# A change to a kernel

A Trainium2 kernel in Tile for eight cores. Each change is traced through the code before it is run; then its result is given, and at the end why.

## The inputs

From the reference program:

~~~python
kernel_name = 'mk_decoder_postln_d1_seqx_r2_33f22c'
~~~

The reference program's inputs, by name, type and shape, before any split over the cores:

~~~text
x: bfloat16 [8, 100, 512]
ctx_1024: bfloat16 [8, 722, 512]
L0_attn_key: bfloat16 [1024, 4, 512]
L0_attn_value: bfloat16 [1024, 4, 512]
L0_attn_u_w: bfloat16 [1024, 512]
L0_attn_u_b: bfloat16 [1024]
L0_attn_v_w: bfloat16 [1024, 512]
L0_attn_v_b: bfloat16 [1024]
L0_attn_o_w: bfloat16 [512, 1024]
L0_attn_o_b: bfloat16 [512]
L0_attn_pos: bfloat16 [8, 1023]
L0_attn_zero: bfloat16 [8, 1]
L0_attn_neg: bfloat16 [8, 1023]
L0_xattn_Wq: bfloat16 [512, 512]
L0_xattn_bq: bfloat16 [512]
L0_xattn_Wk: bfloat16 [512, 512]
L0_xattn_bk: bfloat16 [512]
L0_xattn_Wv: bfloat16 [512, 512]
L0_xattn_bv: bfloat16 [512]
L0_xattn_Wo: bfloat16 [512, 512]
L0_xattn_bo: bfloat16 [512]
L0_ffn_W1: bfloat16 [8, 2048, 512]
L0_ffn_W2: bfloat16 [8, 512, 2048]
L0_ffn_Wr: bfloat16 [8, 512]
~~~

## The kernel

This version passes the check below.

~~~python
from concourse import mybir
import concourse.bass as bass
C = ("core_a", "core_b", "hbm")
AF = mybir.ActivationFunctionType
OP = mybir.AluOpType
AX = mybir.AxisListType
ET = mybir.EngineType
BF = mybir.dt.bfloat16
F32 = mybir.dt.float32
GROUPS = [list(range(8))]
def input_shard_spec():
    return {
        "ctx_1024": (C, None, None),
        "L0_attn_u_w": (C, None),
        "L0_attn_u_b": (C,),
        "L0_attn_v_w": (C, None),
        "L0_attn_v_b": (C,),
        "L0_attn_o_w": (None, C),
        "L0_attn_pos": (C, None),
        "L0_attn_zero": (C, None),
        "L0_attn_neg": (C, None),
        "L0_xattn_Wq": (("core_a", "core_b"), "hbm"),
        "L0_xattn_Wk": (("core_a", "core_b"), "hbm"),
        "L0_xattn_Wv": (("core_a", "core_b"), "hbm"),
        "L0_ffn_W1": (C, None, None),
        "L0_ffn_W2": (C, None, None),
    }
def kernel(tc, ins, outs):
    nc = tc.nc
    out = outs[0]
    x = ins["x"]
    NB = 256
    EXPLN = "natural_log_exp_and_others"
    SILU = "silu_and_others"
    SYNC = mybir.DependencyInfo(mybir.DependencyClass.Sync, mybir.DependencyReason.DATA)
    with (
        tc.sbuf_pool(name="sb", bufs=1) as sb,
        tc.psum_pool(name="pa", bufs=5) as pa,
        tc.psum_pool(name="pt", bufs=3) as pt,
        tc.manual_schedule(engines={ET.PE, ET.Activation, ET.DVE}),
    ):
        V, S, G, T = nc.vector, nc.scalar, nc.gpsimd, nc.tensor
        def psA():
            return pa.tile([128, 512], F32, name="A", tag="A")
        def psF():
            return pt.tile([128, 512], F32, name="T", tag="T")
        def psT():
            return pt.tile([128, 1024], BF, name="T", tag="T")
        def mm(o, lhsT, rhs, start, stop, **kw):
            return T.matmul(o, lhsT=lhsT, rhs=rhs, start=start, stop=stop, skip_group_check=True, **kw)
        pid = nc.sync.partition_id()
        xt = sb.tile([128, 7, 512], BF, name="xt", tag="xt")
        def load_x(g0, g1):
            nc.sync.dma_start(out=xt[:, g0:g1, :], in_=x[:, 0:96, :].rearrange("n (b g) d -> b n g d", g=6)[:, :, g0:g1, :])
        uvw = sb.tile([128, 2, 512], BF, name="uvw")
        load_x(0, 2)
        nc.sync.dma_start(out=uvw[:, 0, :], in_=ins["L0_attn_u_w"][:, :])
        nc.sync.dma_start(out=uvw[:, 1, :], in_=ins["L0_attn_v_w"][:, :])
        load_x(2, 4)
        load_x(4, 6)
        nc.sync.dma_start(out=xt[0:32, 6, :], in_=x[:, 96:100, :].rearrange("n b d -> b n d"))
        wm = sb.tile([128, 3, 256], BF, name="wm")
        for i, k in enumerate("kvq"):
            nc.sync.dma_start(out=wm[:, i, :], in_=ins["L0_xattn_W" + k][:, :])
        ow = sb.tile([128, 4, 128], BF, name="ow")
        nc.sync.dma_start(out=ow[:], in_=ins["L0_attn_o_w"][:, :].rearrange("(t p) f -> p t f", p=128))
        ctx = sb.tile([100, 512], BF, name="ctx")
        nc.sync.dma_start(out=ctx[:], in_=ins["ctx_1024"][0, 0:100, :])
        xr = sb.tile([100, 512], BF, name="xr")
        nc.sync.dma_start(out=xr[:], in_=x[bass.ds(pid, 1), :, :].rearrange("o b d -> (o b) d"))
        rows = sb.tile([1, 5, 512], BF, name="rows")
        for i, k in enumerate(["L0_attn_o_b", "L0_xattn_bq", "L0_xattn_bk", "L0_xattn_bv", "L0_xattn_bo"]):
            nc.sync.dma_start(out=rows[0:1, i, :], in_=ins[k][:].unsqueeze(0))
        wr = sb.tile([8, 512], BF, name="wr")
        nc.sync.dma_start(out=wr[:], in_=ins["L0_ffn_Wr"][:, :])
        won = sb.tile([128, 4, 512], BF, name="won", tag="won")
        nc.sync.dma_start(out=won[:], in_=ins["L0_xattn_Wo"][:, :].rearrange("(t p) d -> p t d", p=128))
        w1 = sb.tile([128, 16, 512], BF, name="w1")
        w2 = sb.tile([128, 4, 2048], BF, name="w2")
        w1v = ins["L0_ffn_W1"][0].rearrange("(t p) d -> p t d", p=128)
        w2v = ins["L0_ffn_W2"][0].rearrange("(t p) f -> p t f", p=128)
        nc.sync.dma_start(out=w1[:, 0:4, :], in_=w1v[:, 0:4, :])
        idn = sb.tile([128, 128], BF, name="idn")
        G.memset(idn[:], 0.0)
        G.affine_select(out=idn[:], in_=idn[:], compare_op=OP.not_equal, fill=1.0, base=0,
                        pattern=[[-1, 128]], channel_multiplier=1)
        hk = sb.tile([64, 8, 8], BF, name="hk")
        G.memset(hk[:], 0.0)
        G.affine_select(out=hk[0:8], in_=hk[0:8], compare_op=OP.not_equal, fill=1.0, base=0,
                        pattern=[[1, 8], [-1, 8]], channel_multiplier=1)
        G.affine_select(out=hk[32:39], in_=hk[32:39], compare_op=OP.not_equal, fill=1.0, base=1,
                        pattern=[[-1, 8], [1, 8]], channel_multiplier=1)
        sel = sb.tile([64, 8, 16, 8], BF, name="sel")
        s8 = sb.tile([64, 8, 8], BF, name="s8")
        G.memset(s8[:], 0.0)
        G.affine_select(out=s8[:], in_=s8[:], compare_op=OP.not_equal, fill=1.0, base=0,
                        pattern=[[1, 8], [-1, 8]], channel_multiplier=0)
        tcol = sb.tile([64, 1], BF, name="tcol")
        V.memset(tcol[:], 0.0)
        G.dma_start(out=tcol[0:1, :], in_=ins["L0_attn_zero"][:, :])
        G.dma_start(out=tcol[1:8, :], in_=ins["L0_attn_pos"][0:1, 0:7].rearrange("o k -> k o"))
        G.dma_start(out=tcol[32:39, :], in_=ins["L0_attn_neg"][0:1, 0:7].rearrange("o k -> k o"))
        ubv = sb.tile([1, 256], BF, name="ubv")
        G.dma_start(out=ubv[:, 0:128], in_=ins["L0_attn_u_b"][:].unsqueeze(0))
        G.dma_start(out=ubv[:, 128:256], in_=ins["L0_attn_v_b"][:].unsqueeze(0))
        bm = sb.tile([128, 16, 8], BF, name="bm")
        G.memset(bm[:], 1.0)
        G.affine_select(out=bm[:], in_=bm[:], compare_op=OP.is_ge, fill=0.0, base=0,
                        pattern=[[-8, 16], [0, 8]], channel_multiplier=1)
        G.affine_select(out=bm[:], in_=bm[:], compare_op=OP.is_ge, fill=0.0, base=7,
                        pattern=[[8, 16], [0, 8]], channel_multiplier=-1)
        ones = sb.tile([128, 512], BF, name="ones")
        V.memset(ones[:], 1.0)
        eps = sb.tile([128, 2], F32, name="eps")
        V.memset(eps[:, 0:1], 1e-5)
        V.memset(eps[:, 1:2], 0.0)
        I100 = idn[0:100, 0:100]
        def warm(k, n=512):
            p = psA()
            for i in range(k):
                mm(p[:, 0:n], ones[:, 0:128], ones[:, 0:n], i == 0, i == k - 1)
        def bankA():
            return pa.tile([128, 1024], BF, name="A", tag="A")
        w1T = sb.tile([128, 64, 128], BF, name="w1T")
        w2T = sb.tile([128, 16, 512], BF, name="w2T")
        wtask = [0]
        def fill_pe(alloc=None, g=None):
            if g is None:
                g = wtask[0]
                wtask[0] += 1
            p = alloc() if alloc else psT()
            for i in range(8):
                f, k = 2 * (g % 8) + i // 4, i % 4
                src = w1[:, f, k * 128:(k + 1) * 128] if g < 8 else w2[:, k, f * 128:(f + 1) * 128]
                T.transpose(p[:, i * 128:(i + 1) * 128], src, idn[:])
            return g, p
        def fill_out(gp, eng):
            g, p = gp
            if g < 8:
                d = w1T[:, 8 * g:8 * g + 8, :].rearrange("p a b -> p (a b)")
            else:
                d = w2T[:, 2 * g - 16:2 * g - 14, :].rearrange("p a b -> p (a b)")
            if eng is S:
                S.copy(d, p[:])
            else:
                V.tensor_copy(d, p[:])
        def fill(eng, alloc=None):
            fill_out(fill_pe(alloc), eng)
        S.preload_act_table_set(EXPLN)
        warm(5)
        ss = sb.tile([128, 7], F32, name="ss")
        V.memset(ss[:], 1.0)
        rms = sb.tile([128, 7], F32, name="rms")
        rr = sb.tile([128, 7], F32, name="rr")
        rb = sb.tile([128, 7], BF, name="rb")
        xT = sb.tile([128, 7, 4, 128], BF, name="xT", tag="xT")
        uvT = sb.tile([128, 4, 2, 128], BF, name="uvT", tag="uvT")
        wmT = sb.tile([128, 768], BF, name="wmT")
        MT = [128] * 6 + [32]
        def sumsq(g, eng):
            m = MT[g]
            sq = sb.tile([128, 512], BF, name=f"sq{g % 4}")
            if eng is S:
                S.activation(out=sq[0:m], in_=xt[0:m, g, :], func=AF.Square, accum_out=ss[0:m, g:g + 1])
            else:
                V.scalar_tensor_tensor(out=sq[0:m], in0=xt[0:m, g, :], scalar=1.0, in1=xt[0:m, g, :],
                                       op0=OP.mult, op1=OP.mult, accum_out=ss[0:m, g:g + 1])
        def xtr(a):
            p = psT()
            n = 0
            for g in range(a, min(a + 2, 7)):
                m = MT[g]
                for k in range(4):
                    T.transpose(p[:, n:n + m], xt[0:m, g, k * 128:(k + 1) * 128], idn[0:m, 0:m])
                    n += m
            if a < 6:
                V.tensor_copy(xT[:, a:a + 2, :, :].rearrange("p a b c -> p (a b c)"), p[:])
            else:
                V.tensor_copy(xT[:, 6, :, 0:32], p[:, 0:128].rearrange("p (a b) -> p a b", a=4))
        puv = []
        def uv(g):
            m = MT[g]
            if g % 2 == 0:
                puv.append(psA())
            c = (g % 2) * 256
            for k in range(4):
                mm(puv[-1][0:m, c:c + 256], xT[:, g, k, 0:m], uvT[:, k, :, :], k == 0 and g % 2 == 0, False)
        V.tensor_copy(sel[:], s8[:].unsqueeze(2).to_broadcast([64, 8, 16, 8]))
        sumsq(0, S)
        xtr(0)
        p = psT()
        for w in range(2):
            for k in range(4):
                T.transpose(p[:, k * 256 + w * 128:k * 256 + w * 128 + 128], uvw[:, w, k * 128:(k + 1) * 128], idn[:])
        sumsq(1, S)
        V.tensor_copy(uvT[:].rearrange("p a b c -> p (a b c)"), p[:])
        sumsq(2, S)
        xtr(2)
        sumsq(3, S)
        sumsq(4, S)
        sumsq(6, S)
        sumsq(5, S)
        uv(0)
        xtr(4)
        uv(1)
        xtr(6)
        pw = psT()
        for a in range(3):
            for k in range(2):
                T.transpose(pw[:, (a * 2 + k) * 128:(a * 2 + k + 1) * 128], wm[:, a, k * 128:(k + 1) * 128], idn[:])
        uv(2)
        S.activation(out=rms[:], in_=ss[:], func=AF.Ln, bias=eps[:, 1:2], scale=1.0 / 512)
        S.activation(out=rms[:], in_=rms[:], func=AF.Exp, scale=0.5)
        S.preload_act_table_set(SILU)
        hkt = sb.tile([64, 8, 8], BF, name="hkt")
        tcf = sb.tile([64, 1], F32, name="tcf")
        V.tensor_copy(tcf[:], tcol[:])
        V.tensor_scalar(out=hkt[:], in0=hk[:], scalar1=tcf[:], scalar2=None, op0=OP.mult)
        V.tensor_scalar(out=rb[:], in0=rms[:], scalar1=1e-8, scalar2=None, op0=OP.add)
        V.tensor_scalar(out=rms[:], in0=rms[:], scalar1=1e-8, scalar2=None, op0=OP.add)
        V.reciprocal(out=rr[:], in_=rms[:])
        prb = psT()
        for g in range(7):
            T.transpose(prb[0:1, g * 128:g * 128 + MT[g]], rb[0:MT[g], g:g + 1], idn[0:MT[g], 0:MT[g]])
        rbT = sb.tile([1, 800], BF, name="rbT")
        V.tensor_copy(rbT[:, 0:512], prb[0:1, 0:512])
        V.tensor_copy(rbT[:, 512:800], prb[0:1, 512:800])
        uv(3)
        V.tensor_copy(wmT[:], pw[:, 0:768])
        def bias(g):
            m = MT[g]
            mm(puv[g // 2][0:m, (g % 2) * 256:(g % 2) * 256 + 256], rbT[0:1, g * 128:g * 128 + m], ubv[:], False, True)
        uvs = sb.tile([128, 7, 2, 128], BF, name="uvs")
        def silu(g):
            m = MT[g]
            S.activation(out=uvs[0:m, g, :, :], in_=puv[g // 2][0:m, (g % 2) * 256:(g % 2) * 256 + 256].rearrange("p (a b) -> p a b", a=2),
                         func=AF.Silu, scale=rr[0:m, g:g + 1])
        for g in range(4):
            bias(g)
            if g % 2:
                silu(g - 1)
                silu(g)
        p = psA()
        for n in range(8):
            mm(p[:, 0:8], sel[:, n, :, :].rearrange("p b n -> p (b n)"), hkt[:, n, :], n == 0, n == 7)
        TT = sb.tile([128, 128], BF, name="TT")
        V.tensor_tensor(out=TT[:].rearrange("p (b n) -> p b n", n=8), in0=p[:, 0:8].unsqueeze(1).to_broadcast([128, 16, 8]), in1=bm[:], op=OP.mult)
        wsum = sb.tile([8, 1], F32, name="wsum")
        V.tensor_reduce(out=wsum[:], in_=wr[:], axis=AX.X, op=OP.add)
        V.tensor_scalar(out=wsum[:], in0=wsum[:], scalar1=1.0 / 512, scalar2=None, op0=OP.mult)
        wc = sb.tile([8, 512], F32, name="wc")
        V.tensor_scalar(out=wc[:], in0=wr[:], scalar1=wsum[:], scalar2=None, op0=OP.subtract)
        wh = sb.tile([8, 2, 512], BF, name="wh")
        V.tensor_copy(wh[:, 0, :], wc[:])
        V.tensor_tensor(out=wh[:, 1, :], in0=wc[:], in1=wh[:, 0, :], op=OP.subtract)
        uv(4)
        uv(5)
        uv(6)
        for g in range(4, 7):
            bias(g)
            if g == 5:
                silu(4)
                silu(5)
        silu(6)
        def gather_w(h, stream):
            w = 512 if h == 0 else 256
            t = sb.tile([128, 8, w], BF, name=f"WT{h}", tag=f"WT{h}")
            with tc.collective(replica_groups=GROUPS, shared_outs=[t[:]], sems=1, stream=stream) as cc:
                inc = cc.remote_dma_broadcast_einops(t[:], wmT[:, 512 * h:512 * h + w], remote_sem=cc.sems[0], repeat="R p f -> S p R f")
                trig = cc.last_trigger
                cc.wait_inc(cc.sems[0], inc, acquire=[t[:]])
            return t, trig
        WT0, trig0 = gather_w(0, "wa")
        NEG = -1.0e30
        mask = sb.tile([100, 4, 100], BF, name="mask")
        G.memset(mask[:], 0.0)
        G.affine_select(out=mask[:], in_=mask[:], compare_op=OP.is_ge, fill=NEG, base=0,
                        pattern=[[0, 4], [-1, 100]], channel_multiplier=1)
        rm = sb.tile([128, 2, 100], BF, name="rm")
        G.memset(rm[:], 0.0)
        G.affine_select(out=rm[:], in_=rm[:], compare_op=OP.is_ge, fill=NEG, base=28,
                        pattern=[[0, 2], [1, 100]], channel_multiplier=-1)
        ce = sb.tile([128, 8, 100], BF, name="ce")
        G.memset(ce[:], 0.0)
        G.affine_select(out=ce[:], in_=ce[:], compare_op=OP.not_equal, fill=1.0, base=-28,
                        pattern=[[0, 8], [-1, 100]], channel_multiplier=1)
        G.affine_select(out=ce[0:32], in_=ce[0:32], compare_op=OP.not_equal, fill=1.0, base=0,
                        pattern=[[-1, 8], [0, 100]], channel_multiplier=1)
        um1 = sb.tile([100, 100], BF, name="um1")
        G.memset(um1[:], 0.0)
        G.affine_select(out=um1[:], in_=um1[:], compare_op=OP.is_gt, fill=-1.0, base=0,
                        pattern=[[1, 100]], channel_multiplier=-1)
        iota1 = sb.tile([100, NB], BF, name="iota1")
        G.iota(iota1[:], pattern=[[1, NB]], base=1, channel_multiplier=0, allow_small_or_imprecise_dtypes=True)
        nm = sb.tile([100, 2, 8], BF, name="nm")
        va = sb.tile([100, 16, 33], BF, name="va")
        G.memset(va[:, :, 32:33], 1.0)
        idn2 = sb.tile([100, 100], BF, name="idn2")
        G.tensor_scalar(out=idn2[:], in0=idn[0:100, 0:100], scalar1=2.0, scalar2=None, op0=OP.mult)
        zT = sb.tile([128, 8, 100], BF, name="zT", tag="zT")
        zv = zT[:, :, 0:96].rearrange("p n (b g) -> p g b n", g=6)
        for h in range(2):
            p = psA()
            pu = psT()
            for g in range(4 * h, min(4 * h + 4, 7)):
                m = MT[g]
                c = (g % 4) * 128
                mm(p[:, c:c + m], uvs[0:m, g, 1, :], TT[0:m, 0:m], g % 4 == 0, g in (3, 6))
                T.transpose(pu[:, c:c + m], uvs[0:m, g, 0, :], idn[0:m, 0:m])
            if h == 1:
                owT = sb.tile([128, 512], BF, name="owT")
                po = psT()
                for t in range(4):
                    T.transpose(po[:, t * 128:(t + 1) * 128], ow[:, t, :], idn[:])
                V.tensor_copy(owT[:], po[:, 0:512])
            ut = sb.tile([128, 512], BF, name=f"ut{h}", tag=f"ut{h}")
            if h == 0:
                V.tensor_copy(ut[:], pu[:, 0:512])
            else:
                S.copy(ut[:, 0:288], pu[:, 0:288])
                ctxT = sb.tile([128, 4, 100], BF, name="ctxT")
                pc = psT()
                for k in range(4):
                    T.transpose(pc[:, k * 100:(k + 1) * 100], ctx[:, k * 128:(k + 1) * 128], I100)
                S.copy(ctxT[:].rearrange("p a b -> p (a b)"), pc[:, 0:400])
            n = 4 if h == 0 else 2
            V.tensor_tensor(out=zv[:, 4 * h:4 * h + n, :, :], in0=p[:, 0:n * 128].rearrange("p (g b n) -> p g b n", g=n, n=8),
                            in1=ut[:, 0:n * 128].rearrange("p (g b n) -> p g b n", g=n, n=8), op=OP.mult)
            if h == 1:
                V.tensor_tensor(out=zT[:, :, 96:100].rearrange("p n b -> p b n"), in0=p[:, 256:288].rearrange("p (b n) -> p b n", n=8),
                                in1=ut[:, 256:288].rearrange("p (b n) -> p b n", n=8), op=OP.mult)
        p = psA()
        for i in range(3):
            for t in range(4):
                mm(p[:, i * 4 + t:i * 4 + t + 1], rows[0:1, (1, 2, 4)[i], t * 128:(t + 1) * 128], ones[0:1, 0:1], i == 0 and t == 0, False)
        cols = sb.tile([128, 12], F32, name="cols")
        V.tensor_copy(cols[:], p[:, 0:12])
        bocol = sb.tile([128, 4], BF, name="bocol")
        V.tensor_copy(bocol[:], p[:, 8:12])
        fill(V)
        part = sb.tile([100, 2, 8, 256], BF, name="part", tag="part")
        for h in range(2):
            for n in range(0, 8, 2):
                p = psA()
                for j in range(2):
                    mm(p[0:100, 256 * j:256 * j + 256], zT[:, n + j, :], owT[:, 256 * h:256 * h + 256], j == 0, j == 1)
                d = part[:, h, n:n + 2, :]
                i = p[0:100, :].rearrange("p (a b) -> p a b", a=2)
                if n % 4 == 0:
                    S.copy(d, i)
                else:
                    V.tensor_copy(d, i)
        S.preload_act_table_set(EXPLN)
        def exchange(src, dst, stream=None):
            with tc.collective(replica_groups=GROUPS, shared_outs=[d[:] for d in dst], sems=len(dst), stream=stream) as cc:
                for h in range(len(dst)):
                    inc = cc.remote_dma_broadcast_einops(dst[h][:], src[h], remote_sem=cc.sems[h], rearrange="R p S f -> S p R f")
                trig = cc.last_trigger
                for h in range(len(dst)):
                    cc.wait_inc(cc.sems[h], inc, acquire=[dst[h][:]])
            return trig
        rec1 = [sb.tile([100, 8, 256], BF, name=f"rec1{h}", tag=f"rec1{h}") for h in range(2)]
        trig1 = exchange([part[:, h, :, :] for h in range(2)], rec1)
        WT1, trig2 = gather_w(1, "wb")
        WTv = [w[:].rearrange("p (t u) (a k c) -> p t u a k c", u=2, a=a, k=2) for a, w in ((2, WT0), (1, WT1))]
        def wT(w, k):
            return WTv[w // 2][:, :, k // 2, w % 2, k % 2, :]
        for i in range(1, 8):
            if i < 4:
                d = nc.sync.dma_start(out=w1[:, 4 * i:4 * i + 4, :], in_=w1v[:, 4 * i:4 * i + 4, :])
            else:
                j = i - 4
                d = nc.sync.dma_start(out=w2[:, :, 512 * j:512 * j + 512], in_=w2v[:, :, 512 * j:512 * j + 512])
            tc.add_manual_dep(d.ins, trig1.ins.name, SYNC, reason="after the exchange")
        lnc = [0]
        def layernorm(p, dst, mid=None, pre=None, w=256):
            i = lnc[0]
            lnc[0] += 1
            st = sb.tile([100, 2, 6], F32, name=f"st{i}")
            mv = sb.tile([100, 2], F32, name=f"mv{i}")
            sc = sb.tile([100, 2], F32, name=f"sc{i}")
            V.bn_stats(out=st[:, 0, :], in_=p[0][0:100, 0:w])
            V.bn_stats(out=st[:, 1, :], in_=p[1][0:100, 0:512 - w])
            V.bn_aggr(out=mv[:], in_=st[:])
            if pre:
                pre()
            S.activation(out=sc[:, 1:2], in_=mv[:, 1:2], func=AF.Ln, bias=eps[0:100, 0:1], scale=1.0)
            S.activation(out=sc[:, 0:1], in_=sc[:, 1:2], func=AF.Exp, scale=-0.5)
            V.scalar_tensor_tensor(out=sc[:, 1:2], in0=mv[:, 0:1], scalar=-1.0, in1=sc[:, 0:1], op0=OP.mult, op1=OP.mult)
            if mid:
                mid(sc[:, 0:1])
            for a, b, q in ((0, w, 0), (w, 512, 1)):
                if q == 0 and not mid:
                    V.tensor_scalar(out=dst[:, a:b], in0=p[q][0:100, 0:b - a], scalar1=mv[:, 0:1], scalar2=sc[:, 0:1], op0=OP.subtract, op1=OP.mult)
                else:
                    S.activation(out=dst[:, a:b], in_=p[q][0:100, 0:b - a], func=AF.Identity, bias=sc[:, 1:2], scale=sc[:, 0:1])
        def acc2(terms):
            ps = [psA(), psA()]
            return ps, lambda h, a, b: [mm(ps[h][0:100, 0:256], terms[i][0], terms[i][1][:, 256 * h:256 * h + 256] if len(terms[i]) == 2 else terms[i][1][h][:, terms[i][2], :], i == 0, i == len(terms) - 1) for i in range(a, b)]
        kT = sb.tile([128, 4, 100], BF, name="kT")
        p = psA()
        for t in range(4):
            for k in range(4):
                mm(p[:, t * 100:(t + 1) * 100], wT(0, k)[:, t, :], ctxT[:, k, :], t == 0 and k == 0, t == 3 and k == 3)
        V.tensor_tensor(out=kT[:], in0=p[:, 0:400].rearrange("p (a b) -> p a b", a=4),
                        in1=cols[:, 4:8].unsqueeze(2).to_broadcast([128, 4, 100]), op=OP.add)
        terms = [(ones[0:1, 0:100], rows[0:1, 0, :]), (idn2[:], xr[:])] + [(I100, rec1, r) for r in range(8)]
        px, add = acc2(terms)
        p = psA()
        add(0, 0, 1)
        add(1, 0, 1)
        mm(p[0:100, :], ones[0:1, 0:100], rows[0:1, 3, :], True, False)
        add(0, 1, 2)
        add(1, 1, 2)
        for k in range(4):
            mm(p[0:100, :], ctxT[:, k, :], wT(1, k), False, k == 3)
        S.copy(va[:, :, 0:32], p[0:100, :].rearrange("p (h d) -> p h d", h=16))
        woT = sb.tile([128, 4, 512], BF, name="woT")
        def wo_part(h, copy):
            p = psT()
            for k in range(2):
                for t in range(4):
                    T.transpose(p[:, k * 512 + t * 128:k * 512 + t * 128 + 128], won[:, t, (2 * h + k) * 128:(2 * h + k) * 128 + 128], idn[:])
            copy(woT[:, 2 * h:2 * h + 2, :].rearrange("p a b -> p (a b)"), p[:])
        add(0, 2, 10)
        add(1, 2, 10)
        DA = 384
        PC = ((0, DA), (DA, 512))
        ov = [sb.tile([100, 8, b - a], BF, name=f"ov{a}", tag=("part", "rec11")[h]) for h, (a, b) in enumerate(PC)]
        ovr = [sb.tile([100, 8, b - a], BF, name=f"ovr{a}", tag=("xt", "rec10")[h]) for h, (a, b) in enumerate(PC)]
        wcT = sb.tile([128, 4, 2, 8], BF, name="wcT")
        p = psT()
        for k in range(4):
            for h in range(2):
                T.transpose(p[:, (2 * k + h) * 8:(2 * k + h) * 8 + 8], wh[:, h, k * 128:(k + 1) * 128], idn[0:8, 0:8])
        pwc = p
        ps = []
        def s_mask():
            ps.append(psA())
            mm(ps[-1][0:100, 0:400], I100, mask[:].rearrange("p a b -> p (a b)"), True, False)
        for i in range(2):
            s_mask()
        for t in ov:
            G.memset(t[:].rearrange("p a b -> p (a b)").bitcast(F32), 0.0)
        fl = fill_pe()
        x1 = sb.tile([100, 512], BF, name="x1")
        layernorm(px, x1, pre=lambda: V.tensor_copy(wcT[:].rearrange("p a b c -> p (a b c)"), pwc[:, 0:64]))
        fill_out(fl, S)
        pM = psF()
        for i in range(4):
            for k in range(4):
                for h in range(2):
                    mm(pM[:, 8 * i:8 * i + 8], won[:, k, i * 128:(i + 1) * 128], wcT[:, k, h, :], i == k == h == 0, False)
        for k in range(4):
            for h in range(2):
                mm(pM[0:1, 32:40], bocol[:, k:k + 1], wcT[:, k, h, :], False, k == 3 and h == 1)
        mT = sb.tile([128, 4, 2, 8], BF, name="mT")
        bw = sb.tile([1, 2, 8], BF, name="bw")
        pm = pM[:, 0:32].rearrange("p (a b) -> p a b", a=4)
        V.tensor_copy(mT[:, :, 0, :], pm)
        V.tensor_copy(bw[:, 0, :], pM[0:1, 32:40])
        V.tensor_tensor(out=mT[:, :, 1, :], in0=pm, in1=mT[:, :, 0, :], op=OP.subtract)
        V.tensor_tensor(out=bw[:, 1, :], in0=pM[0:1, 32:40], in1=bw[:, 0, :], op=OP.subtract)
        def transpose4(src, dst):
            p = psT()
            for k in range(4):
                T.transpose(p[:, k * 100:(k + 1) * 100], src[:, k * 128:(k + 1) * 128], I100)
            V.tensor_copy(dst[:].rearrange("p a b -> p (a b)"), p[:, 0:400])
        x1T = sb.tile([128, 4, 100], BF, name="x1T")
        transpose4(x1, x1T)
        for i in range(2):
            s_mask()
        wo_part(0, S.copy)
        qT = sb.tile([128, 4, 100], BF, name="qT")
        p = [psA(), psF()]
        for k in range(4):
            for t in range(4):
                c = (t % 3) * 100
                mm(p[t // 3][:, c:c + 100], wT(2, k)[:, t, :], x1T[:, k, :], t % 3 == 0 and k == 0, t in (2, 3) and k == 3)
        V.tensor_tensor(out=qT[:, 0:3, :], in0=p[0][:, 0:300].rearrange("p (a b) -> p a b", a=3),
                        in1=cols[:, 0:3].unsqueeze(2).to_broadcast([128, 3, 100]), op=OP.add)
        S.activation(out=qT[:, 3, :], in_=p[1][:, 0:100], func=AF.Identity, bias=cols[:, 3:4], scale=1.0)
        fill(S)
        PT = sb.tile([100, 16, 100], BF, name="PT")
        pst = []
        def s_max(i):
            V.tensor_reduce(out=nm[:, i // 2, 4 * (i % 2):4 * (i % 2) + 4], in_=ps[i][0:100, 0:400].rearrange("p (a b) -> p a b", a=4),
                            axis=AX.X, op=OP.max, negate=True)
        def s_part(i, reduce=True):
            q = slice(32 * i, 32 * i + 32)
            for t in range(4):
                mm(ps[i][0:100, t * 100:(t + 1) * 100], qT[q, t, :], kT[q, t, :], False, t == 3, tile_position=(32 * i, 0))
            if reduce:
                s_max(i)
        def st_part(i):
            q = slice(32 * i, 32 * i + 32)
            p = psA()
            pst.append(p)
            for t in range(4):
                mm(p[0:100, t * 100:(t + 1) * 100], kT[q, t, :], qT[q, t, :], t == 0, False, tile_position=(32 * i, 0))
        def nm_part(h):
            p = psT()
            T.transpose(p[0:8, 0:100], nm[:, h, :], I100)
            V.tensor_copy(rm[0:8, h, :], p[0:8, 0:100])
        def exp_part(i):
            p = pst[i]
            for t in range(4):
                mm(p[0:100, t * 100:(t + 1) * 100], ce[:, 4 * (i % 2) + t, :], rm[:, i // 2, :], False, t == 3)
            S.activation(out=PT[:, 4 * i:4 * i + 4, :], in_=p[0:100, 0:400].rearrange("p (a b) -> p a b", a=4),
                         func=AF.Exp, scale=1.0 / 32 ** 0.5)
        at = sb.tile([100, 16, 32], BF, name="at")
        atv = at[:].rearrange("p (t i) d -> p i t d", i=4)
        rs = sb.tile([100, 16], F32, name="rs")
        def pv_part(g):
            p = psA()
            for e in range(8):
                i, t = (8 * g + e) // 4, e % 4
                mm(p[0:100, e * 33:(e + 1) * 33], PT[:, 8 * g + e, :], va[:, 4 * t + i, :], e == 0, e == 7)
            pv = p[0:100, 0:264].rearrange("p (i t d) -> p i t d", i=2, t=4)
            rsv = rs[:, 8 * g:8 * g + 8].rearrange("p (i t) -> p i t", i=2)
            V.reciprocal(out=rsv, in_=pv[:, :, :, 32])
            V.tensor_tensor(out=atv[:, 2 * g:2 * g + 2, :, :], in0=pv[:, :, :, 0:32],
                            in1=rsv.unsqueeze(3).to_broadcast([100, 2, 4, 32]), op=OP.mult)
        s_part(0)
        s_part(1)
        s_part(2)
        s_part(3, False)
        st_part(0)
        wo_part(1, S.copy)
        st_part(1)
        st_part(2)
        nm_part(0)
        warm(3, 256)
        exp_part(0)
        exp_part(1)
        st_part(3)
        s_max(3)
        nm_part(1)
        warm(1)
        plg = psF()
        px = [psA(), psA()]
        mm(plg[0:100, 0:8], ones[0:1, 0:100], bw[:, 0, :], True, False)
        mm(plg[0:100, 0:8], ones[0:1, 0:100], bw[:, 1, :], False, False)
        for h in range(2):
            mm(px[h][0:100, 0:256], ones[0:1, 0:100], rows[0:1, 4, 256 * h:256 * h + 256], True, False)
        warm(1)
        exp_part(2)
        exp_part(3)
        pv_part(0)
        for h in range(2):
            mm(px[h][0:100, 0:256], I100, x1[:, 256 * h:256 * h + 256], False, False)
        for h in range(2):
            for k in range(4):
                mm(plg[0:100, 0:8], x1T[:, k, :], wcT[:, k, h, :], False, False)
        pv_part(1)
        fill(S)
        atT = sb.tile([128, 4, 100], BF, name="atT")
        transpose4(at[:].rearrange("p h d -> p (h d)"), atT)
        fill(S)
        for h in range(2):
            for k in range(4):
                mm(px[h][0:100, 0:256], atT[:, k, :], woT[:, k, 256 * h:256 * h + 256], False, k == 3)
        for h in range(2):
            for k in range(4):
                mm(plg[0:100, 0:8], atT[:, k, :], mT[:, k, h, :], False, h == 1 and k == 3)
        lg = sb.tile([100, 8], F32, name="lg")
        mx = sb.tile([100, 8], F32, name="mx")
        ld = sb.tile([100, 8], F32, name="ld")
        tk = sb.tile([100, 8], F32, name="tk")
        ex = sb.tile([100, 8], F32, name="ex")
        def router_top():
            V.tensor_copy(lg[:], plg[0:100, 0:8])
            V.max(out=mx[:], in_=lg[:])
            V.tensor_scalar(out=ld[:], in0=lg[:], scalar1=mx[:, 0:1], scalar2=None, op0=OP.subtract)
            V.tensor_scalar(out=tk[:], in0=lg[:], scalar1=mx[:, 1:2], scalar2=None, op0=OP.is_ge)
        def router_exp(rstd):
            S.activation(out=ex[:], in_=ld[:], func=AF.Exp, scale=rstd)
        x2 = sb.tile([100, 512], BF, name="x2")
        layernorm(px, x2, mid=router_exp, pre=router_top)
        gu = sb.tile([100, 8], F32, name="gu")
        gs = sb.tile([100, 1], F32, name="gs")
        V.scalar_tensor_tensor(out=gu[:], in0=tk[:], scalar=1.0, in1=ex[:], op0=OP.mult, op1=OP.mult, accum_out=gs[:])
        V.reciprocal(out=gs[:], in_=gs[:])
        gt = sb.tile([100, 8], F32, name="gt")
        V.tensor_scalar(out=gt[:], in0=gu[:], scalar1=gs[:], scalar2=None, op0=OP.mult)
        ge = sb.tile([100, 8], F32, name="ge")
        with tc.collective(replica_groups=GROUPS, shared_outs=[ge[:]], sems=1, stream="g") as cc:
            inc = cc.remote_dma_broadcast_einops(ge[:].unsqueeze(2), gt[:].unsqueeze(2), remote_sem=cc.sems[0], rearrange="R p S f -> S p R f")
            cc.wait_inc(cc.sems[0], inc, acquire=[ge[:]])
        xg = sb.tile([100, 8, 512], BF, name="xg", tag="xg")
        with tc.collective(replica_groups=GROUPS, shared_outs=[xg[:]], sems=1) as cc:
            inc = cc.remote_dma_broadcast_einops(xg[:], x2[:], remote_sem=cc.sems[0], repeat="R p f -> S p R f")
            cc.wait_inc(cc.sems[0], inc, acquire=[xg[:]])
        fill(V)
        fill(S)
        fill(V, bankA)
        fill(S, bankA)
        fill(S)
        mkb = sb.tile([100, 2, 8], BF, name="mkb")
        V.tensor_scalar(out=mkb[:, 0, :], in0=ge[:], scalar1=0.0, scalar2=None, op0=OP.is_gt)
        V.tensor_tensor_scan(out=mkb[:, 1, :], data0=ones[0:100, 0:8], data1=mkb[:, 0, :], initial=0.0, op0=OP.mult, op1=OP.add)
        p = psA()
        mm(p[0:100, 0:8], um1[:], mkb[:, 0, :], True, False)
        mm(p[0:100, 0:8], ones[0:100, 0:100], mkb[:, 1, :], False, False)
        mm(p[0:1, 8:9], mkb[:, 1, 7:8], ones[0:100, 0:1], False, True)
        ps1 = sb.tile([100, 8], F32, name="ps1")
        V.scalar_tensor_tensor(out=ps1[:], in0=p[0:100, 0:8], scalar=1.0, in1=mkb[:, 0, :], op0=OP.add, op1=OP.mult)
        cnt = sb.tile([1, 1], mybir.dt.int32, name="cnt")
        S.copy(cnt[:], p[0:1, 8:9])
        fill(S)
        fill(S, bankA)
        Pm = sb.tile([100, 8, NB], BF, name="Pm")
        order = [2, 0, 1, 3, 4, 5, 6, 7]
        wid = lambda j: min(100 * (j + 1), NB)
        for j in order:
            V.tensor_scalar(out=Pm[:, j, :], in0=iota1[:], scalar1=ps1[:, j:j + 1], scalar2=None, op0=OP.is_equal)
        S.preload_act_table_set(SILU)
        PmT = sb.tile([128, 2, 800], BF, name="PmT")
        pp = [psT(), psT()]
        for j in order:
            for m in range(2):
                T.transpose(pp[m][:, j * 100:(j + 1) * 100], Pm[:, j, m * 128:(m + 1) * 128], I100)
        for m in range(2):
            V.tensor_copy(PmT[:, m, :], pp[m][:, 0:800])
        gb = sb.tile([100, 8, 2], BF, name="gb")
        V.tensor_copy(gb[:, :, 0], ge[:])
        V.tensor_tensor(out=gb[:, :, 1], in0=ge[:], in1=gb[:, :, 0], op=OP.subtract)
        xgT = sb.tile([128, 4, NB], BF, name="xgT", tag="xgT")
        pg = [psA() for _ in range(4)]
        for j in order:
            for k in range(4):
                w = wid(j)
                mm(pg[k][:, 0:w], xg[:, j, k * 128:(k + 1) * 128], Pm[:, j, 0:w], j == order[0], j == order[-1])
        for k in range(4):
            if k % 2:
                S.copy(xgT[:, k, :], pg[k][:, 0:NB])
            else:
                V.tensor_copy(xgT[:, k, :], pg[k][:, 0:NB])
        pgs = psA()
        for m in range(2):
            for j in range(m, 8):
                mm(pgs[:, 2 * m:2 * m + 2], Pm[:, j, m * 128:(m + 1) * 128], gb[:, j, :], m == j == 0, j == 7)
        gsl = sb.tile([128, 2], F32, name="gsl")
        V.tensor_reduce(out=gsl[:], in_=pgs[:, 0:4].rearrange("p (m h) -> p m h", m=2), axis=AX.X, op=OP.add)
        for g in range(4):
            fill(V, bankA if g == 3 else None)
        assert wtask[0] == 16, wtask
        NX = 128
        count = nc.values_load(cnt[0:1, 0:1], min_val=0, max_val=800)
        def over():
            js = range(2, 8)
            Px = sb.tile([100, 8, NX], BF, name="Px", tag="uvT")
            for j in js:
                V.tensor_scalar(out=Px[:, j, :], in0=iota1[:, 0:NX], scalar1=psx[:, j:j + 1], scalar2=None, op0=OP.is_equal)
            p = psA()
            for j in js:
                for k in range(4):
                    mm(p[:, k * NX:(k + 1) * NX], xg[:, j, k * 128:(k + 1) * 128], Px[:, j, :], j == js[0] and k == 0, j == js[-1] and k == 3)
            gx = sb.tile([128, 4, NX], BF, name="gx", tag="ut0")
            V.tensor_copy(gx[:].rearrange("p a b -> p (a b)"), p[:])
            pT = psT()
            for j in js:
                T.transpose(pT[:, j * 100:(j + 1) * 100], Px[:, j, :], I100)
            PxT = sb.tile([128, 800], BF, name="PxT", tag="zT")
            V.tensor_copy(PxT[:, 200:800], pT[:, 200:800])
            p = psA()
            for j in js:
                mm(p[:, 0:2], Px[:, j, :], gb[:, j, :], j == js[0], j == js[-1])
            gslx = sb.tile([128, 1], F32, name="gslx")
            V.tensor_reduce(out=gslx[:], in_=p[:, 0:2], axis=AX.X, op=OP.add)
            hs = sb.tile([NX, 2048], BF, name="hs", tag="WT1")
            hx = sb.tile([128, 16, NX], BF, name="hx", tag="won")
            w1k = w1T[:].rearrange("p (f k) c -> p k f c", k=4)
            for g in range(4):
                p = psA()
                for k in range(4):
                    mm(p[:], gx[:, k, :], w1k[:, k, 4 * g:4 * g + 4, :], k == 0, k == 3)
                S.activation(out=hs[:, 512 * g:512 * g + 512], in_=p[:], func=AF.Silu)
            for g in range(2):
                p = psT()
                for f in range(8):
                    T.transpose(p[:, f * 128:(f + 1) * 128], hs[:, (8 * g + f) * 128:(8 * g + f + 1) * 128], idn[:])
                V.tensor_copy(hx[:, 8 * g:8 * g + 8, :].rearrange("p a b -> p (a b)"), p[:])
            p = psA()
            for f in range(16):
                mm(p[:], hx[:, f, :], w2T[:, f, :], f == 0, f == 15)
            yx = sb.tile([128, 512], BF, name="yx", tag="ut1")
            V.tensor_scalar(out=yx[:], in0=p[:], scalar1=gslx[:], scalar2=None, op0=OP.mult)
            for j in js:
                p = psA()
                mm(p[0:100, :], PxT[:, j * 100:(j + 1) * 100], yx[:], True, True)
                for h, (a, b) in enumerate(PC):
                    V.tensor_tensor(out=ov[h][:, j, :], in0=p[0:100, a:b], in1=ov[h][:, j, :], op=OP.add)
            V.tensor_scalar(out=psx[:], in0=psx[:], scalar1=float(NX), scalar2=None, op0=OP.subtract)
        with tc.If(count > NB):
            psx = sb.tile([100, 8], F32, name="psx")
            V.tensor_scalar(out=psx[:], in0=ps1[:], scalar1=float(NB), scalar2=None, op0=OP.subtract)
            with tc.For_i(NB, count, NX):
                over()
        exchange([t[:] for t in ov], ovr)
        hT = sb.tile([128, 16, NB], BF, name="hT", tag="hT")
        for g in range(8):
            p = psA()
            for i in range(2):
                f = 2 * g + i
                for k in range(4):
                    mm(p[:, i * NB:(i + 1) * NB], w1T[:, f * 4 + k, :], xgT[:, k, :], i == 0 and k == 0, i == 1 and k == 3)
            S.activation(out=hT[:, 2 * g:2 * g + 2, :], in_=p[:].rearrange("p (a b) -> p a b", a=2), func=AF.Silu)
        y = [sb.tile([128, 2, b - a], BF, name=f"y{a}") for a, b in PC]
        snd = [sb.tile([100, 8, b - a], BF, name=f"snd{a}", tag=("xT", "sndb")[h]) for h, (a, b) in enumerate(PC)]
        rec2 = [sb.tile([100, 8, b - a], BF, name=f"rec2{a}", tag=("xg", "rec2b")[h]) for h, (a, b) in enumerate(PC)]
        def down(h, m):
            a, b = PC[h]
            p = psA()
            for f in range(16):
                mm(p[:, 0:b - a], hT[:, f, m * 128:(m + 1) * 128], w2T[:, f, a:b], f == 0, f == 15)
            if m == 0:
                V.tensor_scalar(out=y[h][:, m, :], in0=p[:, 0:b - a], scalar1=gsl[:, m:m + 1], scalar2=None, op0=OP.mult)
            else:
                S.activation(out=y[h][:, m, :], in_=p[:, 0:b - a], func=AF.Copy, scale=gsl[:, m:m + 1])
        def tok(m, j):
            return PmT[:, m, j * 100:(j + 1) * 100]
        down(0, 0)
        down(0, 1)
        S.preload_act_table_set(EXPLN)
        down(1, 0)
        for j in range(8):
            p = psA()
            for m in range(min(j, 1) + 1):
                mm(p[0:100, 0:DA], tok(m, j), y[0][:, m, :], m == 0, m == min(j, 1))
            if j % 2:
                V.tensor_copy(snd[0][:, j, :], p[0:100, 0:DA])
            else:
                S.copy(snd[0][:, j, :], p[0:100, 0:DA])
        down(1, 1)
        pb = [psA(), psA()]
        for m in range(2):
            for j in range(m, 8):
                c = (j % 4) * 128
                mm(pb[j // 4][0:100, c:c + 128], tok(m, j), y[1][:, m, :], m == 0 and j % 4 == 0, m == 1 and j % 4 == 3)
        for q in range(2):
            d = snd[1][:, 4 * q:4 * q + 4, :]
            i = pb[q][0:100, :].rearrange("p (a b) -> p a b", a=4)
            if q == 0:
                V.tensor_copy(d, i)
            else:
                S.copy(d, i)
        exchange([t[:] for t in snd], rec2)
        px = [psA(), psA()]
        for h, (a, b) in enumerate(PC):
            mm(px[h][0:100, 0:b - a], I100, x2[:, a:b], True, False)
        for h, (a, b) in enumerate(PC):
            for r in range(8):
                mm(px[h][0:100, 0:b - a], I100, ovr[h][:, r, :], False, False)
        for h, (a, b) in enumerate(PC):
            for r in range(8):
                mm(px[h][0:100, 0:b - a], I100, rec2[h][:, r, :], False, r == 7)
        x3 = sb.tile([100, 512], BF, name="x3")
        layernorm(px, x3, w=DA)
        fin = sb.tile([100, 8, 512], BF, name="fin", tag="hT")
        with tc.collective(replica_groups=GROUPS, shared_outs=[fin[:]], sems=1) as cc:
            inc = cc.remote_dma_broadcast_einops(fin[:], x3[:], remote_sem=cc.sems[0], repeat="R p f -> S p R f")
            cc.wait_inc(cc.sems[0], inc, acquire=[fin[:]])
        ov = out[:, :, :].rearrange("n b d -> b n d")
        nc.sync.dma_start(out=ov[:, 0:4, :], in_=fin[:, 0:4, :])
        S.dma_start(out=ov[:, 4:8, :], in_=fin[:, 4:8, :])
~~~

## The check

Each version is built for the chip and then run in the instruction-level simulator with its race detector on. The run must end, and the outputs must be finite and agree with the reference within bounds. A version can fail by a data race, a semaphore race, a deadlock, NaN or inf, wrong values, a read of memory that it has not written, or a refusal by the build. The simulator fills memory that was never written with NaN and refuses most reads of bytes that still belong to an earlier tile. Tile gives a tile its slot at its first write; tiles of one tag take their slots in the order in which the code first writes them, while other ready work may be reordered; a deadlock over slots is found when the kernel is built.

## Change 1, to the kernel above

~~~diff
--- before.py
+++ after.py
@@ -625,6 +625,7 @@
         gb = sb.tile([100, 8, 2], BF, name="gb")
         V.tensor_copy(gb[:, :, 0], ge[:])
         V.tensor_tensor(out=gb[:, :, 1], in0=ge[:], in1=gb[:, :, 0], op=OP.subtract)
+        count = nc.values_load(cnt[0:1, 0:1], min_val=0, max_val=800)
         xgT = sb.tile([128, 4, NB], BF, name="xgT", tag="xgT")
         pg = [psA() for _ in range(4)]
         for j in order:
@@ -642,11 +643,9 @@
                 mm(pgs[:, 2 * m:2 * m + 2], Pm[:, j, m * 128:(m + 1) * 128], gb[:, j, :], m == j == 0, j == 7)
         gsl = sb.tile([128, 2], F32, name="gsl")
         V.tensor_reduce(out=gsl[:], in_=pgs[:, 0:4].rearrange("p (m h) -> p m h", m=2), axis=AX.X, op=OP.add)
-        for g in range(4):
-            fill(V, bankA if g == 3 else None)
+        fls = [fill_pe(bankA if i == 3 else None) for i in range(4)]
         assert wtask[0] == 16, wtask
         NX = 128
-        count = nc.values_load(cnt[0:1, 0:1], min_val=0, max_val=800)
         def over():
             js = range(2, 8)
             Px = sb.tile([100, 8, NX], BF, name="Px", tag="uvT")
@@ -695,9 +694,13 @@
         with tc.If(count > NB):
             psx = sb.tile([100, 8], F32, name="psx")
             V.tensor_scalar(out=psx[:], in0=ps1[:], scalar1=float(NB), scalar2=None, op0=OP.subtract)
+            for fl in fls:
+                fill_out(fl, V)
             with tc.For_i(NB, count, NX):
                 over()
         exchange([t[:] for t in ov], ovr)
+        for fl in fls:
+            fill_out(fl, V)
         hT = sb.tile([128, 16, NB], BF, name="hT", tag="hT")
         for g in range(8):
             p = psA()
~~~

### Trace

1. The hunks, in order.
 - Hunk 1 puts `count = nc.values_load(cnt[0:1, 0:1], ...)` after the `gb` writes; it reads SBUF tile `cnt`.
 - Hunk 2 replaces four `fill(V, ...)` calls by `fls = [fill_pe(...)]`, four PSUM tiles (tags T, T, T, A) without copies, and removes the old `values_load`.
 - Hunk 3 adds four `fill_out(fl, V)` inside `tc.If(count > NB)`, before the `For_i`.
 - Hunk 4 adds the same four copies after `exchange([t[:] for t in ov], ovr)`. Both groups write `w2T`.

2. The moved load. `cnt` is written by `S.copy(cnt[:], p[0:1, 8:9])`, which stands before the `Pm` loop and so still before the new place. The same name is read, the bounds are unchanged, and `count` is first used at `tc.If(count > NB)`. Nothing between writes `cnt`. This closes.

3. The indices of the fills. Calls before the hunk: `fill(V)` after `bocol` is g=0; `fl = fill_pe()` is 1; `fill(S)` after `qT` is 2; the two around `atT` are 3 and 4; the five after the `xg` gather are 5 to 9; the two after `cnt` are 10 and 11. So `fls` takes 12, 13, 14, 15, and `assert wtask[0] == 16` holds. `fill_out` for g≥8 writes `w2T[:, 2*g-16:2*g-14]`: 8:10, 10:12, 12:14, 14:16. The source is `w2[:, k, f*128:...]` with f from 8 to 15, as before.

4. Are the PSUM slots available when `fls` is first written? Tag T has `bufs=3`, tag A has `bufs=5`. The last T tiles before it are `pp[0]` and `pp[1]`, last read by `V.tensor_copy(PmT[:, m, :], pp[m][:, 0:800])`, which stands earlier on DVE. `fls[0..2]` therefore get all three T slots. On A, `pg` takes four and `pgs` one; `fls[3]` takes the slot of `pg[0]`, free after its copy into `xgT`. The PE writes themselves can go ahead.

5. Does the `If` give the T slots back? `for fl in fls: fill_out(fl, V)` in the body reads them, but hunk 4 reads the same four tiles again. A tile is released only after all of its accessors, and the last of these is the copy after the `exchange` of `ov`. So throughout the `If` body T has 3 live tiles of 3, and A has 1 of 5.

6. What in the body asks for a slot? In `over()`: `p = psA()` repeatedly, with 4 A slots left and one or two live tiles at once, which is enough. Then `pT = psT()`, whose first write is `T.transpose(pT[:, j * 100:(j + 1) * 100], Px[:, j, :], I100)` with j=2. It needs a T slot. Holders: `fls[0]`, `fls[1]`, `fls[2]`. A second request follows: `p = psT()` in `for g in range(2)` for `hx`.

7. Could the slot be released some other way? The oldest holder, `fls[0]`, needs its second `fill_out` on V. That copy stands after the `If` in the code; the `If` is scheduled as one discrete unit, so nothing from outside can be interleaved into it, and `tc.manual_schedule(engines={ET.PE, ET.Activation, ET.DVE})` names DVE as manually scheduled. The copy must follow the `If`; the `If` contains the transpose that waits for the copy. That is a cycle. Does it matter whether `count > NB` holds at run time? No: the body is laid out at build time, whatever the input, so the slot is asked for anyway.

8. The values, had slots sufficed. The body needs all of `w2T` in `mm(p[:], hx[:, f, :], w2T[:, f, :], ...)`; the four copies in the `If` supply chunks 8 to 15 before the loop. The later copies rewrite the same bytes before `down` reads `w2T`. Both are V reads of PSUM into SBUF bf16, which VectorE may do. Writing twice the same data changes nothing, and the fault is not here.

9. Other PSUM sharing: each T or A tile is one 2 KiB bank, so the live `fls` tiles share no bank with the `psA` tiles of `over()`. No collision follows from the new copies.

10. Weighing. The moved load and doubled copies are sound in data. The slots are not: three T tiles are kept live across a block that itself needs a T tile, while tag T has three buffers. This holds on every schedule and is met while the kernel is built, ahead of any simulation. The forecast is a deadlock over the T slots, with `pT` in `over()` waiting for `fls[0]`, whose release lies behind the `If`.

Verdict before the run: it deadlocks (chance of passing: 4 in 100).

### Result

The version deadlocked.

~~~text
concourse.bass_interp.DeadlockException: Deadlock detected!
Tile A_1155 (needed by I-1136, BassTileLoopBlock from kernel.py::699) is waiting for a slot of tag 'A' (without tag= or offset=, a tile's tag is its name) of pool 'pa' (bufs=5); only 1 of that tag's slots is held (by A_1120), but this control-flow block can't start until as many are free as its body uses.
If the tiles on a line above must be live at the same time, raise bufs= for their tag or give some of them another tag.
Core 0, ins I-1762, BassTileRelease from test.py::544 deadlocked waiting for instruction I-1152, InstTensorScalarPtr from kernel.py::653 to complete in instruction I-1762
Core 0, ins I-1762, BassTileRelease from test.py::544 deadlocked waiting for instruction I-1289, InstTensorScalarPtr from kernel.py::693 to complete in instruction I-1762
Core 0, ins I-1762, BassTileRelease from test.py::544 deadlocked waiting for instruction I-1149, InstTensorScalarPtr from kernel.py::653 to complete in instruction I-1762
Core 0 deadlocked waiting for tile slot A_1155 (space=PSUM, bytes=262144, tag=Some("A_pa_98")) in instruction I-1136
~~~

## Trying a fix

The message concerns tag A. The loop block at line 699, `with tc.For_i(NB, count, NX):`, cannot start until as many A slots are free as its body uses. `over()` calls `psA()` 13 times (1, 1, 4, 1, 6), so likely all five slots are wanted; step 6 counted only simultaneous tiles. A_1120, likely `fls[3]`, holds one slot, because hunk 4 reads it again after the `If`. Lines 653 and 693, named in the release lines, are inside the stuck loop. The three `psT()` calls likewise want the T slots held by `fls[0..2]`. A repair must leave no PSUM tile live across the loop. Copying before the `If` would give up the deferral, so each path makes its own transposes: g=12 to 15 in the arm, and again after the exchange.

~~~diff
--- before.py
+++ after.py
@@ -644,6 +644,4 @@
         gsl = sb.tile([128, 2], F32, name="gsl")
         V.tensor_reduce(out=gsl[:], in_=pgs[:, 0:4].rearrange("p (m h) -> p m h", m=2), axis=AX.X, op=OP.add)
-        fls = [fill_pe(bankA if i == 3 else None) for i in range(4)]
-        assert wtask[0] == 16, wtask
         NX = 128
         def over():
@@ -695,11 +693,12 @@
             psx = sb.tile([100, 8], F32, name="psx")
             V.tensor_scalar(out=psx[:], in0=ps1[:], scalar1=float(NB), scalar2=None, op0=OP.subtract)
-            for fl in fls:
-                fill_out(fl, V)
+            for g in range(12, 16):
+                fill_out(fill_pe(bankA if g == 15 else None, g), V)
             with tc.For_i(NB, count, NX):
                 over()
         exchange([t[:] for t in ov], ovr)
-        for fl in fls:
-            fill_out(fl, V)
+        for g in range(4):
+            fill(V, bankA if g == 3 else None)
+        assert wtask[0] == 16, wtask
         hT = sb.tile([128, 16, NB], BF, name="hT", tag="hT")
         for g in range(8):
~~~

The arm's four PSUM tiles have their last reads before the loop, and the later four are first written after the `If`, so five A and three T slots can be free at line 699. The explicit g leaves `wtask` at 12, and the moved assert still finds 16. The loop reads `w2T` complete, and the second copies write equal bytes before `down`. The remaining risk is how slots used inside the arm are returned before its nested loop. Chance of passing: 82 in 100.

The patched version passed the check.

The pass confirms that the loop block gets its slots once no `fls` tile outlives it. It tested no hunk alone, so the shortage of T slots stays a count from the code; the patched version was not run on a chip. The patch cures the fault and keeps the late copies, but gives up the early transposes. "must leave no PSUM tile live across the loop" is too strong: a body using fewer slots could leave room.

## Why change 1 failed

The deciding rule is in the message: a control-flow block "can't start until as many are free as its body uses". The peak of tiles live at once does not count. Four free A slots were refused, so the body is counted at five. The earlier kernel met this because each `fill(V, ...)` copied its tile out before the `If`, and no PSUM tile was held across the loop.

On a chip. The build stops while the instructions are being ordered, so no program exists and nothing reaches a chip.

The trace in hindsight. The forecast of a deadlock was right, but it named the wrong tag: the trace blamed T, and the message names A. Step 5 decided it: the second `fill_out` keeps the four tiles live through the `If`.

Step 6 is false in "4 A slots left and one or two live tiles at once, which is enough": the loop is admitted as a block. Step 10 is false in "with `pT` in `over()` waiting for `fls[0]`": the loop block waits for an A tile. Step 7 makes the same slip in "the `If` contains the transpose that waits for the copy": the waiting instruction is the loop block as a whole, though the copy behind the `If` does close the cycle.

The T shortage remains by the code's counts, unnamed by the message; the patched version has neither shortage. The build's deadlock bears out step 7's argument that the run-time value of `count` does not matter.

To carry over. When PSUM tiles are kept live by a read after it across a Tile loop or `If` that does not itself use them, add the held slots of each tag to what the block's whole body uses, not to its peak of live tiles, and compare the sum with `bufs`. The body's use cannot exceed `bufs`: the 13 A tiles here take all five slots, which the earlier kernel could give because it held none.
